# A change to a kernel

A Trainium2 kernel in Tile for eight cores. Each change is traced through the code before it is run; then its result is given, and at the end why.

## The inputs

From the reference program:

~~~python
kernel_name = 'mk_seq_preln_d2_jaxref_r8_4f5690'
~~~

The reference program's inputs, by name, type and shape, before any split over the cores:

~~~text
L0_attn_x: bfloat16 [4, 512, 256]
L0_attn_Wq: bfloat16 [256, 256]
L0_attn_bq: bfloat16 [256]
L0_attn_Wk: bfloat16 [256, 256]
L0_attn_bk: bfloat16 [256]
L0_attn_Wv: bfloat16 [256, 256]
L0_attn_bv: bfloat16 [256]
L0_attn_Wo: bfloat16 [256, 256]
L0_attn_bo: bfloat16 [256]
L0_ffn_router_w: bfloat16 [256, 64]
L0_ffn_router_bias: bfloat16 [64]
L0_ffn_wg: bfloat16 [64, 256, 64]
L0_ffn_wu: bfloat16 [64, 256, 64]
L0_ffn_wd: bfloat16 [64, 64, 256]
L0_ffn_swg: bfloat16 [2, 256, 256]
L0_ffn_swu: bfloat16 [2, 256, 256]
L0_ffn_swd: bfloat16 [2, 256, 256]
L1_attn_gamma: bfloat16 [256]
L1_attn_beta: bfloat16 [256]
L1_attn_W1: bfloat16 [128, 256]
L1_attn_b1: bfloat16 [128]
L1_attn_W2: bfloat16 [64, 128]
L1_attn_b2: bfloat16 [64]
L1_attn_W3: bfloat16 [1, 64]
L1_attn_b3: bfloat16 [1]
L1_attn_Wqkv: bfloat16 [192, 256]
L1_attn_bqkv: bfloat16 [192]
L1_attn_Wout: bfloat16 [256, 64]
L1_attn_bout: bfloat16 [256]
L1_ffn_weight: bfloat16 [256, 256]
L1_ffn_scale_weight: bfloat16 [256]
L1_ffn_bias: bfloat16 [256]
~~~

## The kernel

This version passes the check below. Parts that the changes do not touch are left out, as marked.

~~~python
import contextlib
import concourse.bass as bass
from concourse import mybir
BF = mybir.dt.bfloat16
F16 = mybir.dt.float16
F32 = mybir.dt.float32
I32 = mybir.dt.int32
ACT = mybir.ActivationFunctionType
OP = mybir.AluOpType
AX = mybir.AxisListType
GROUP = [list(range(8))]
NEG = -1.0e30
def input_shard_spec():
    return {"L0_attn_x": (("core_a", "core_b"), None, None)}
def kernel(tc, ins, outs):
# ... lines 16 to 19 left out
    partner = (pid // 2) * 2 + (1 - par)
    def mm(o, pairs, **kw):
        n = len(pairs)
        for i, (l, r) in enumerate(pairs):
            nc.tensor.matmul(o, l, r, start=(i == 0), stop=(i == n - 1), **kw)
    with tc.sbuf_pool(name="c", bufs=1) as C, tc.sbuf_pool(name="w", bufs=2) as W:
        mes = contextlib.ExitStack()
        M = mes.enter_context(tc.sbuf_pool(name="m", bufs=1))
        xin = ins["L0_attn_x"]
        x_sb = C.tile([128, 4, 256], BF, name="x_sb")
        wa = {n: M.tile([128, 2, 256], BF, name=f"wa_{n}") for n in "qkvo"}
        def ld(eng, o, i):
            eng.dma_start(out=o, in_=i)
        def row(n):
            return ins[n][:].rearrange("(o f) -> o f", o=1)
        def col(n):
            return ins[n][:].rearrange("(p o) -> p o", o=1)
        ld(nc.sync, x_sb[:, 0:2, :], xin[0, bass.ds(par * 256, 256), :].rearrange("(t p) f -> p t f", p=128))
        ld(nc.scalar, x_sb[:, 2:4, :], xin[0, bass.ds(256 - par * 256, 256), :].rearrange("(t p) f -> p t f", p=128))
        for n, e in zip("qkvo", (nc.sync, nc.scalar, nc.sync, nc.scalar)):
            ld(e, wa[n][:], ins[f"L0_attn_W{n}"][:, :].rearrange("(p k) f -> p k f", k=2))
        bqk = C.tile([128, 2, 2], BF, name="bqk")
        ld(nc.scalar, bqk[:, 0, :], ins["L0_attn_bq"][:].rearrange("(m p) -> p m", p=128))
        ld(nc.scalar, bqk[:, 1, :], ins["L0_attn_bk"][:].rearrange("(m p) -> p m", p=128))
        rows = C.tile([1, 4, 256], BF, name="rows")
        bvc = C.tile([128, 2], BF, name="bvc")
        ld(nc.sync, bvc[:], ins["L0_attn_bv"][:].rearrange("(p k) -> p k", k=2))
        ld(nc.sync, rows[:, 1, :], row("L0_attn_bo"))
        rw = C.tile([128, 2, 64], BF, name="rw")
        ld(nc.sync, rw[:], ins["L0_ffn_router_w"][:, :].rearrange("(p k) f -> p k f", k=2))
# ... lines 50 to 54 left out
        ld(nc.sync, SG[:].rearrange("p s k f -> p s (k f)"), ins["L0_ffn_swg"][:].rearrange("s (p k) f -> p s (k f)", k=2))
        ld(nc.sync, SU[:].rearrange("p s k f -> p s (k f)"), ins["L0_ffn_swu"][:].rearrange("s (p k) f -> p s (k f)", k=2))
        ld(nc.sync, SD[:], ins["L0_ffn_swd"][:].rearrange("s (m p) d -> p (s m) d", p=128))
# ... lines 58 to 60 left out
        w1n = C.tile([128, 256], BF, name="w1n")
        ld(nc.sync, w1n[:], ins["L1_attn_W1"][:, :])
        w2n = C.tile([64, 128], BF, name="w2n")
        ld(nc.sync, w2n[:], ins["L1_attn_W2"][:, :])
        wqn = C.tile([96, 2, 256], BF, name="wqn")
        ld(nc.sync, wqn[:], ins["L1_attn_Wqkv"][:, :].rearrange("(m p) f -> p m f", p=96))
        won = C.tile([128, 2, 64], BF, name="won")
        ld(nc.sync, won[:], ins["L1_attn_Wout"][:, :].rearrange("(m p) f -> p m f", p=128))
        wfn = C.tile([128, 2, 256], BF, name="wfn")
        ld(nc.sync, wfn[:], ins["L1_ffn_weight"][:, :].rearrange("(m p) f -> p m f", p=128))
        swt = C.tile([128, 2], BF, name="swt")
        ld(nc.sync, swt[:], ins["L1_ffn_scale_weight"][:].rearrange("(m p) -> p m", p=128))
# ... lines 73 to 75 left out
        ld(nc.sync, gb[:, 0, :], ins["L1_attn_gamma"][:].rearrange("(p k) -> p k", k=2))
        ld(nc.sync, gb[:, 1, :], ins["L1_attn_beta"][:].rearrange("(p k) -> p k", k=2))
# ... lines 78 to 81 left out
        for g in range(2):
            ld(nc.sync, b2[64 * g:64 * g + 64, :], col("L1_attn_b2"))
            ld(nc.sync, w3c[64 * g:64 * g + 64, :], ins["L1_attn_W3"][:, :].rearrange("o p -> p o"))
        b3 = C.tile([128, 1], BF, name="b3")
        ld(nc.sync, b3[:], row("L1_attn_b3").to_broadcast([128, 1]))
# ... lines 87 to 89 left out
        for c in range(4):
            e = slice(16 * c, 16 * c + 16)
            for wt, n in ((G, "L0_ffn_wg"), (U, "L0_ffn_wu")):
                stg = M.tile([128, 16, 2, 64], BF, name="stg", bufs=6)
                ld(nc.sync, stg[:].rearrange("p e k f -> p e (k f)"), ins[n][e].rearrange("e (p k) f -> p e (k f)", k=2))
                big.append((wt, e, stg))
            ld(nc.sync, D[:, 8 * c:8 * c + 8, :], ins["L0_ffn_wd"][e].rearrange("(a b) f d -> (b f) a d", b=2))
        kip = tc.keep_in_program_order
        def relayout(a, b):
            for wt, e, stg in big[a:b]:
                kip(nc.gpsimd.tensor_copy(wt[:, :, e, :], stg[:].rearrange("p e k f -> p k e f")))
        id32 = C.tile([128, 128], F32, name="id32")
        nc.gpsimd.memset(id32[:], 1.0)
        nc.gpsimd.affine_select(out=id32[:], in_=id32[:], pattern=[[-1, 128]], compare_op=OP.is_equal, fill=0.0, base=0, channel_multiplier=1)
        half = C.tile([128, 32], F32, name="half")
        nc.gpsimd.memset(half[:], 0.5)
        onec = C.tile([128, 1], F16, name="onec")
        nc.vector.memset(onec[:], 1.0)
        one32 = C.tile([128, 128], F32, name="one32")
        nc.vector.memset(one32[:], 1.0)
        phalf = C.tile([128, 4], F32, name="phalf")
        nc.gpsimd.memset(phalf[:], -0.5)
        id16 = C.tile([128, 128], F16, name="id16")
        nc.vector.tensor_copy(id16[:], id32[:])
        id2 = C.tile([128, 64], F16, name="id2")
        nc.vector.tensor_tensor(id2[:], id16[:, 0:64], id16[:, 64:128], op=OP.add)
        sel = M.tile([128, 64, 64], F16, name="sel")
        def sel_build(a, b):
            nc.scalar.copy(sel[:, a:b, :], id2[:, a:b, None].to_broadcast([128, b - a, 64]))
        sel_build(0, 32)
        idb = C.tile([128, 128], BF, name="idb")
        nc.vector.tensor_copy(idb[:], id32[:])
        idn = C.tile([128, 128], BF, name="idn")
# ... lines 123 to 128 stand in the diff
            st = W.tile([128, n, 6], F32, name=f"st_{name}")
            mv = W.tile([128, n, 2], F32, name=f"mv_{name}")
            rs = W.tile([128, n], F32, name=f"rs_{name}")
            for t in range(n):
                nc.vector.bn_stats(out=st[:, t, :], in_=src(t))
                nc.vector.bn_aggr(out=mv[:, t, :], in_=st[:, t, :])
            nc.gpsimd.tensor_scalar(rs[:], mv[:, :, 1], 1e-5, None, op0=OP.add)
            nc.gpsimd.tensor_tensor(rs[:], rs[:], phalf[:, :n], op=OP.pow)
            return mv, rs
        def ln_apply(o, src, mv, rs, t):
            nc.vector.tensor_scalar(o, src, mv[:, t, 0:1], rs[:, t:t + 1], op0=OP.subtract, op1=OP.mult)
        x1 = C.tile([128, 2, 256], F32, name="x1")
        xThi = C.tile([128, 2, 256], F16, name="xThi")
        xTlo = C.tile([128, 2, 256], BF, name="xTlo")
        combT = C.tile([128, 256], F16, name="combT")
        k4 = C.tile([128, 8, 512], F16, name="k4")
        q4 = C.tile([128, 8, 256], F16, name="q4")
        v4 = C.tile([128, 4, 32, 32], F16, name="v4")
        with tc.psum_pool(name="pa", bufs=2) as PA, tc.sbuf_pool(name="a", bufs=1) as A:
            wz = A.tile([128, 512], BF, name="wz")
            nc.vector.memset(wz[:], 0.0)
            pwz = PA.tile([128, 512], F32, name="pwz", tag="s", bufs=4)
            for _ in range(11):
# ... lines 152 to 156 left out
            for hf in range(2):
                mv, rs = ln_stats(lambda t: x_sb[:, 2 * hf + t, :], 2, "a")
                for t2 in range(2):
                    t = 2 * hf + t2
                    ln_apply(xn[:, t, :], x_sb[:, t, :], mv, rs, t2)
                    for k in range(2):
                        nc.tensor.transpose(pT[:, k, 128 * t:128 * t + 128], xn[:, t, k::2], id32[:])
                o = slice(256 * hf, 256 * hf + 256)
                nc.scalar.copy(aThi[:, :, o], pT[:, :, o])
# ... lines 166 to 177 left out
            def proj(m):
                pq = PA.tile([128, 512], F32, name="pq", tag="s", bufs=4)
                mm(pq[:, :256], [(wa["q"][:, k, 128 * m:128 * m + 128], a[:, k, 0:256]) for k in range(2) for a in (aThi, aTlo)])
                nc.vector.tensor_scalar(qT[:, m, :], pq[:, :256], bqk[:, 0, m:m + 1], 0.5, op0=OP.add, op1=OP.mult)
                pk = PA.tile([128, 512], F32, name="pk", tag="s", bufs=4)
                mm(pk[:], [(wa["k"][:, k, 128 * m:128 * m + 128], a[:, k, :]) for k in range(2) for a in (aThi, aTlo)])
                nc.scalar.activation(kT[:, m, :], pk[:], ACT.Identity, bias=bqk[:, 1, m:m + 1])
            def scores(t, m):
# ... lines 186 to 188 left out
                nc.vector.tensor_reduce(nmax[:, t, 2 * m:2 * m + 2], ps[:], axis=AX.X, op=OP.max, negate=True)
# ... lines 190 to 192 left out
            def vproj(t):
                pv = PA.tile([128, 512], F32, name="pv", tag="s", bufs=4)
                mm(pv[:, :256], [(a[:, k, 128 * t:128 * t + 128], wa["v"][:, k, :]) for k in range(2) for a in (aThi, aTlo)])
                nc.scalar.copy(vhi[:, t, :], pv[:, :256])
                nc.vector.tensor_tensor(vlo[:, t, :], pv[:, :256], vhi[:, t, :], op=OP.subtract)
            def ptrans(t, m):
                pt = PA.tile([128, 2, 4, 128], F16, name="pt", tag="s", bufs=4)
# ... lines 200 to 203 left out
            def avo(t):
                nc.vector.reciprocal(rinv[:, t, :], rsum[:, t, :])
                pf = PA.tile([128, 4, 64], F32, name="pf", tag="s", bufs=4)
                for h in range(4):
                    mm(pf[:, h, :], [(PT[t][:, h, j, :], v[:, j, 64 * h:64 * h + 64]) for j in range(4) for v in (vhi, vlo)])
                nc.vector.tensor_tensor(f32t[:, t, :].rearrange("p (h d) -> p h d", h=4), pf[:], rinv[:, t, :, None].to_broadcast([128, 4, 64]), op=OP.mult)
                pfT = PA.tile([128, 2, 128], F32, name="pfT", tag="s", bufs=4)
                for k in range(2):
                    nc.tensor.transpose(pfT[:, k, :], f32t[:, t, k::2], id32[:])
                fhi = W.tile([128, 2, 128], F16, name="fhi")
                flo = W.tile([128, 2, 128], BF, name="flo")
                nc.scalar.copy(fhi[:], pfT[:])
                nc.vector.tensor_tensor(flo[:], pfT[:], fhi[:], op=OP.subtract)
                po = PA.tile([128, 512], F32, name="po", tag="s", bufs=4)
                mm(po[:, :256], [(a[:, k, :], wa["o"][:, k, :]) for k in range(2) for a in (fhi, flo)])
                nc.vector.tensor_tensor(x1[:, t, :], po[:, :256], xb[:, t, :], op=OP.add)
            bvb = A.tile([128, 2, 128], BF, name="bvb")
            nc.vector.tensor_copy(bvb[:], bvc[:, :, None].to_broadcast([128, 2, 128]))
            pbo = PA.tile([128, 512], F32, name="pbo", tag="s", bufs=4)
# ... lines 223 to 225 left out
            mm(pbo[:, :256], [(bvb[:, k, :], wa["o"][:, k, :]) for k in range(2)] + [(ones[:, :128], rows[:, 1, :])])
            nc.vector.tensor_tensor(xb[:], x_sb[:, 0:2, :], pbo[:, None, 0:256].to_broadcast([128, 2, 256]), op=OP.add)
# ... lines 228 to 242 left out
            pT2 = PA.tile([128, 2, 256], F32, name="pT2", tag="s", bufs=4)
            prb = PA.tile([128, 512], F32, name="prb", tag="s", bufs=4)
            nc.tensor.matmul(prb[:, :64], ones[:, :128], rb_row[:], start=True, stop=True)
            rbb = A.tile([128, 64], F32, name="rbb")
            nc.vector.tensor_copy(rbb[:], prb[:, :64])
            for t in range(2):
                mv, rs = ln_stats(lambda _: x1[:, t, :], 1, "b")
                ln_apply(xn2[:, t, :], x1[:, t, :], mv, rs, 0)
                for k in range(2):
                    nc.tensor.transpose(pT2[:, k, 128 * t:128 * t + 128], xn2[:, t, k::2], id32[:])
                o = slice(128 * t, 128 * t + 128)
                nc.scalar.copy(xThi[:, :, o], pT2[:, :, o])
                nc.vector.tensor_tensor(xTlo[:, :, o], pT2[:, :, o], xThi[:, :, o], op=OP.subtract)
            relayout(3, 8)
            kip(nc.gpsimd.memset(k4[:], 1.0))
            kip(nc.gpsimd.memset(q4[:], 0.0))
            kip(nc.gpsimd.memset(v4[:], 0.0))
            kip(nc.gpsimd.memset(v4[:].rearrange("p j (r s) x -> p (j r) (s x)", r=4)[:, :, 2:2 + 35 * 7 + 1:35], 1.0))
            lgt = C.tile([128, 2, 64], F32, name="lgt")
            lb = C.tile([128, 2, 64], F32, name="lb")
            for t in range(2):
                pl = PA.tile([128, 512], F32, name="pl", tag="s", bufs=4)
                mm(pl[:, :64], [(a[:, k, 128 * t:128 * t + 128], rw[:, k, :]) for k in range(2) for a in (xThi, xTlo)])
                nm = W.tile([128, 1], F32, name="nm")
                nc.vector.tensor_reduce(nm[:], pl[:, :64], axis=AX.X, op=OP.max, negate=True)
                nc.scalar.activation(lgt[:, t, :], pl[:, :64], ACT.Exp, bias=nm[:])
                nc.vector.tensor_tensor(lb[:, t, :], pl[:, :64], rbb[:], op=OP.add)
            sel_build(32, 64)
        def top4(t):
# ... lines 272 to 274 left out
            nc.vector.scalar_tensor_tensor(cm[:], lb[:, t, :], m8[:, 3:4], lgt[:, t, :], op0=OP.is_ge, op1=OP.mult)
            cs = W.tile([128, 1], F32, name="cs")
            nc.vector.reduce_sum(cs[:], cm[:], axis=AX.X)
            nc.vector.reciprocal(cs[:], cs[:])
            nc.vector.tensor_scalar(cm[:], cm[:], cs[:], None, op0=OP.mult)
# ... lines 280 to 283 left out
        w1T = C.tile([128, 2, 128], F32, name="w1T")
# ... lines 285 to 288 left out
        bqe = C.tile([1, 192], F16, name="bqe")
        w2T = C.tile([128, 64], BF, name="w2T")
        wqkT = C.tile([128, 2, 128], F16, name="wqkT")
        wtT = C.tile([128, 2, 192], F16, name="wtT")
# ... lines 293 to 297 left out
        x2 = C.tile([128, 2, 256], F32, name="x2")
        with tc.psum_pool(name="pm", bufs=2, reuse_waits="tile") as PM, tc.psum_pool(name="pmo", bufs=1, reuse_waits="tile") as PMO, tc.sbuf_pool(name="ms", bufs=4, reuse_waits="tile") as MS:
# ... lines 300 to 302 left out
            def gu(un):
                pg = PM.tile([128, 2, 256], F32, name="pg")
                pu = PM.tile([128, 2, 256], F32, name="pu")
                for pd, S_, E_ in ((pg, SG, G), (pu, SU, U)):
                    for i in range(2):
# ... lines 308 to 312 left out
                        mm(pd[:, i, :], [(ws[k], xThi[:, k, :]) for k in range(2)])
                sg = MS.tile([128, 2, 256], F32, name="sg")
                anchor["act"] = nc.scalar.activation(sg[:], pg[:], ACT.Silu).ins
                return pu, sg
            def mul(un, pu, sg):
                if un < 2:
                    hh = MS.tile([128, 2, 256], F16, name="hh")
                    nc.vector.tensor_tensor(hh[:], pu[:], sg[:], op=OP.mult)
                    hhs[un] = hh
                else:
                    su = MS.tile([128, 2, 256], F32, name="su")
                    anchor["dve"] = nc.vector.tensor_tensor(su[:], pu[:], sg[:], op=OP.mult).ins
                    sus[un] = su
            def selm(un):
# ... lines 327 to 331 left out
                nc.vector.tensor_tensor(hh[:], pcb[:], sus[un][:], op=OP.mult)
                hhs[un] = hh
            def down(un):
                for i in range(2):
                    dw = SD[:, 2 * un + i, :] if un < 2 else D[:, 2 * (un - 2) + i, :]
                    for t in range(2):
                        anchor["pe"] = nc.tensor.matmul(acc[t][:, :256], hhs[un][:, i, 128 * t:128 * t + 128], dw, start=(un == 0 and i == 0), stop=(un == n_units - 1 and i == 1)).ins
            gb32 = C.tile([128, 2], F32, name="gb32")
            def prep():
# ... lines 341 to 345 left out
                for k in range(2):
                    nc.tensor.transpose(tp[:, 128 * k:128 * k + 128], w1n[:, k::2], idb[:])
# ... lines 348 to 353 left out
                for k in range(2):
                    nc.vector.tensor_scalar(w1T[:, k, :], tp[:, 128 * k:128 * k + 128], gb32[:, k:k + 1], None, op0=OP.mult)
                nc.scalar.copy(w2T[:], tp[:, 256:320])
                nc.scalar.copy(woT[:], tp[0:64, 768:1024])
                wraw = MS.tile([128, 2, 192], BF, name="wraw", bufs=1)
                for k in range(2):
                    nc.scalar.copy(wraw[:, k, :], tp[:, 384 + 192 * k:384 + 192 * k + 192])
                    nc.scalar.activation(wtT[:, k, :], wraw[:, k, :], ACT.Copy, scale=gb32[:, k:k + 1])
                    for i in range(2):
                        nc.vector.tensor_copy(wqkT[:, k, 64 * i:64 * i + 64].rearrange("p (r d s) -> p r d s", r=4, d=2),
                                              wtT[:, k, 64 * i:64 * i + 64].rearrange("p (r s d) -> p r d s", r=4, s=8))
                pbq = PM.tile([128, 512], F32, name="pbq", tag="pcb")
                mm(pbq[0:1, 0:192], [(gb[:, 1, k:k + 1], wraw[:, k, :]) for k in range(2)] + [(ones[:, 0:1], bqkv[:])])
                nc.vector.tensor_copy(bqe[:], pbq[0:1, 0:192])
                for i in range(2):
                    nc.vector.tensor_copy(bqkr[:, 64 * i:64 * i + 64].rearrange("p (r d s) -> p r d s", r=4, d=2),
                                          bqe[:, 64 * i:64 * i + 64].rearrange("p (r s d) -> p r d s", r=4, s=8))
                kh = wtT[:, :, 64:128].rearrange("p k (h d) -> p k h d", d=2)
                kb = bqe[:, 64:128].rearrange("p (h d) -> p h d", d=2)
                for d in range(2):
                    nc.scalar.copy(wksT[:, :, 32 * d:32 * d + 32], kh[:, :, :, d])
                    nc.scalar.copy(bks[:, 32 * d:32 * d + 32], kb[:, :, d])
                    op = (OP.add, OP.subtract)[d]
# ... lines 377 to 379 left out
                nc.tensor.matmul(pfb[:, 0:256], ones[:, :128], rows[:, 3, :], start=True, stop=True)
                nc.scalar.copy(fbb[:], pfb[:, 0:256])
                wfm = W.tile([128, 2], F32, name="wfm")
                for m in range(2):
                    nc.vector.tensor_scalar(wff[:, m, :], wfn[:, m, :], swt[:, m:m + 1], None, op0=OP.mult)
                    nc.vector.reduce_sum(wfm[:, m:m + 1], wff[:, m, :], axis=AX.X)
                nc.vector.tensor_scalar(wfm[:], wfm[:], 1.0 / 256, None, op0=OP.mult)
# ... lines 387 to 392 left out
                nc.scalar.copy(wfT[:].rearrange("p a b -> p (a b)"), tp2[:, 0:512])
            st = [gu(0), gu(1)]
            cs16 = []
            for t in range(2):
                cs16.append(top4(t))
                mul(t, *st[t])
            for t in range(2):
                pc = PM.tile([128, 1024], F16, name="pc", tag="pcb")
                nc.tensor.transpose(pc[:, :128], cs16[t][:].rearrange("p a b -> p (a b)"), id16[:])
                nc.vector.tensor_copy(combT[:, 128 * t:128 * t + 128], pc[:, :128])
            for un in range(2, n_units + 2):
                if un < n_units:
                    pu_sg = gu(un)
                if 3 <= un <= n_units:
                    selm(un - 1)
                down(un - 2)
                if un < n_units:
                    mul(un, *pu_sg)
                if un == 8:
                    with tc.issue_after(anchor["act"]), tc.issue_after(anchor["dve"]), tc.issue_after(anchor["pe"]):
                        prep()
            for t in range(2):
                nc.vector.tensor_tensor(x2[:, t, :], acc[t][:, :256], x1[:, t, :], op=OP.add)
        mes.close()
# ... lines 417 to 422 stand in the diff
        call = LC.tile([128, 512], F16, name="call")
        af = LC.tile([128, 256], F32, name="af")
        qk16 = LC.tile([128, 512], F16, name="qk16")
# ... lines 426 to 432 stand in the diff
            r2 = B.tile([128, 2, 2], F32, name="r2")
            pT3 = PB.tile([128, 2, 256], F32, name="pT3", tag="s")
            for t in range(2):
                nc.vector.bn_stats(out=st[:, t, :], in_=x2[:, t, :])
                nc.vector.bn_aggr(out=mv[:, t, :], in_=st[:, t, :])
            nc.vector.tensor_scalar(r2[:, 0, :], mv[:, :, 1], 1.0 + 1e-5, 1e-10, op0=OP.mult, op1=OP.add)
            nc.gpsimd.tensor_tensor(r2[:, 0, :], r2[:, 0, :], phalf[:, 0:2], op=OP.pow)
            nc.vector.tensor_scalar(r2[:, 1, :], mv[:, :, 1], 1e-5, None, op0=OP.add)
            kip(nc.gpsimd.tensor_tensor(r2[:, 1, :], r2[:, 1, :], phalf[:, 0:2], op=OP.pow))
            for t in range(2):
                nc.vector.tensor_scalar(xl[:, t, :], x2[:, t, :], mv[:, t, 0:1], r2[:, 0, t:t + 1], op0=OP.subtract, op1=OP.mult)
                for k in range(2):
                    nc.tensor.transpose(pT3[:, k, 128 * t:128 * t + 128], xl[:, t, k::2], id32[:])
# ... lines 446 to 452 stand in the diff
            with tc.collective(replica_groups=GROUP, shared_outs=[every_c[:], every_x[:]], sems=2) as cc:
                s0, s1 = cc.sems
                cc.remote_dma_broadcast_einops(every_c[:], call[:, 0:256], remote_sem=s0, repeat="R p f -> S p R f")
                cc.remote_dma_broadcast_einops(every_x[:], px[0][:], remote_sem=s1, repeat="R p f -> S p R f")
# ... lines 457 to 466 stand in the diff
            def av_tile(t, shape, dt, name):
                return P1.tile(shape, dt, name=name, tag="sim" if t else "av")
            tok = LC.tile([128, 4, 192], F32, name="tok")
            kmx = LC.tile([128, 2], F32, name="kmx")
            kdg = LC.tile([128, 2, 128], F32, name="kdg")
            mtab = LC.tile([128, 256], F32, name="mtab")
            qpn = LC.tile([128, 2, 2, 2, 32], F32, name="qpn")
# ... lines 474 to 489 stand in the diff
                nc.scalar.copy(qk16[:], pq[:])
                for r in range(4):
# ... lines 492 to 542 stand in the diff
                base = 128 * t + 2 * s
                def relu_pair(eng, c4, e, name, bufs):
# ... lines 545 to 556 stand in the diff
                    for e in range(2):
                        nc.tensor.matmul(pz[64 * e:64 * e + 64, ci, :], w2T[:], prq[(2 * cp + ci, e)][:], start=True, stop=True)
                nc.scalar.activation(zts[n // 2][:, 2 * cp:2 * cp + 2, :], pz[:], ACT.Relu, bias=b2[:])
            def third(n):
                if n % 2 == 0:
                    return
                t, s = n // 32, (n % 32) // 2
                if s == 0:
                    psims[t] = P1.tile([128, 512], F32, name="psim", tag="sim")
                for c4 in range(4):
                    nc.tensor.matmul(psims[t][32 * c4:32 * c4 + 32, :], w3big[:, 30 - 2 * s:62 - 2 * s], zts[n // 2][:, c4, :], start=(s == 0), stop=(s == 15), skip_group_check=True)
            def close(t):
                sim = L1.tile([128, 512], F32, name="sim")
                nc.vector.tensor_scalar(sim[:], psims[t][:], b3[:], None, op0=OP.add)
                dg = sim[:, 128 * t:128 * t + 128]
                nc.vector.tensor_tensor(dg, dg, notI[:], op=OP.mult)
                sims[t] = sim
            sels, unTs, slTs, okt = {}, {}, {}, LC.tile([128, 2, 32], F16, name="okt")
            def select(t):
                sim = sims[t]
                wk = L1.tile([128, 512], F32, name="wk")
                m8 = L1.tile([128, 7, 8], F32, name="m8")
                cur = sim
                for r in range(7):
                    nc.vector.max(out=m8[:, r, :], in_=cur[:])
                    yield
                    if r < 6:
                        nc.vector.match_replace(out=wk[:], in_to_replace=m8[:, r, :], in_values=cur[:], imm_value=-3.0e38)
                        cur = wk
                        yield
                sl = LC.tile([128, 512], BF, name=f"sl{t}")
                nc.vector.tensor_scalar(sl[:], sim[:], m8[:, 6, 2:3], None, op0=OP.is_ge)
                sels[t] = sl
                yield
            def flip(t):
                pmt = av_tile(t, [128, 1024], BF, "pmt")
                for j in range(4):
                    nc.tensor.transpose(pmt[:, 128 * j:128 * j + 128], sels[t][:, 128 * j:128 * j + 128], idb[:])
                slT = LC.tile([128, 4, 128], BF, name=f"slT{t}")
                nc.vector.tensor_copy(slT[:].rearrange("p a b -> p (a b)"), pmt[:, :512])
                slTs[t] = slT
            def inverse(t):
                unT = LC.tile([128, 4, 128], BF, name=f"unT{t}")
                nc.scalar.activation(unT[:], slTs[t][:], ACT.Identity, scale=-1.0, bias=1.0)
                unTs[t] = unT
            def true_shift(t):
                mask = L1.tile([128, 512], BF, name="mask")
                nc.vector.tensor_scalar(mask[:], sels[t][:], 1.0, -NEG, op0=OP.subtract, op1=OP.mult)
                mx = L1.tile([128, 4, 8], F32, name="mx")
                junk = L1.tile([128, 512], BF, name="junk")
                for s in range(8):
                    for rp in range(2):
                        pa = at_tile()
                        for ri in range(2):
                            r = 2 * rp + ri
                            nc.tensor.matmul(pa[:, ri, :], q4[32 * r:32 * r + 2, s, 128 * t:128 * t + 128], k4[32 * r:32 * r + 2, s, :], start=True, stop=True)
                        for ri in range(2):
                            r = 2 * rp + ri
                            nc.vector.tensor_tensor_reduce(out=junk[:], in0=pa[:, ri, :], in1=mask[:], scale=1.0, scalar=-3.0e38, op0=OP.add, op1=OP.max, accum_out=mx[:, r, s:s + 1])
# ... lines 616 to 622 stand in the diff
                        nc.tensor.matmul(pa[:, ri, :].rearrange("p (s i) -> p s i", s=4), idn[:], unTs[t][:, j, None, :].to_broadcast([128, 4, 128]), start=True, stop=False, skip_group_check=True)
                for si in range(4):
                    s = 4 * sh + si
# ... lines 626 to 637 stand in the diff
                    for r in range(4):
                        nc.tensor.matmul(pav[32 * r:32 * r + 32, :128], v4[:, j, 8 * r + 4 * sh + si, :], pes[r // 2][:, r % 2, si, :],
                                         start=first and si == 0, stop=last and si == 3, skip_group_check=True)
            order = [(j, sh) for j in range(4) for sh in range(2)]
            def finish(t, pav):
                avs = L1.tile([128, 128], F32, name="avs")
                nc.vector.tensor_copy(avs[:], pav[:, :128])
                pao = av_tile(t, [128, 512], F32, "pao")
                nc.tensor.transpose(pao[:, :128], avs[:], id32[:])
                yield
                pv3 = pao[:, :128].rearrange("p (r x) -> p r x", r=4)[:, :, 0:24].rearrange("p r (s d) -> p r s d", d=3)
                lsum = L1.tile([128, 4, 8], F32, name="lsum")
                nc.scalar.copy(lsum[:], pv3[:, :, :, 2])
                ri_ = L1.tile([128, 4, 8], F32, name="ri_")
                nc.vector.reciprocal(ri_[:], pv3[:, :, :, 2])
                ao = L1.tile([128, 4, 8, 2], F16, name="ao")
                nc.vector.tensor_tensor(ao[:], pv3[:, :, :, 0:2], ri_[:, :, :, None].to_broadcast([128, 4, 8, 2]), op=OP.mult)
                yield
                ok1 = L1.tile([128, 2, 32], F32, name="ok1")
# ... lines 657 to 659 left out
                nc.gpsimd.tensor_tensor(okt[:, t, :], ok1[:, 0, :], ok1[:, 1, :], op=OP.mult)
                pat = av_tile(t, [128, 1024], F16, "pat2")
# ... lines 662 to 664 left out
                yield
                pou = av_tile(t, [128, 512], F32, "pou")
                mm(pou[:, :256], [(aoT[:], woT[:]), (ones[:, :128], rows[:, 2, :])])
                x3 = L1.tile([128, 1, 256], F32, name="x3")
                nc.vector.tensor_tensor(x3[:, 0, :], pou[:, :256], res[:, t, :], op=OP.add)
                yield
                x3b = L1.tile([128, 256], F32, name="x3b")
                ptf = av_tile(t, [128, 512], F32, "ptf")
                for k in range(2):
                    nc.tensor.transpose(ptf[:, 128 * k:128 * k + 128], x3[:, 0, k::2], id32[:])
                mv, rs = ln_stats(lambda _: x3[:, 0, :], 1, "f")
                xfT = L1.tile([128, 2, 128], F16, name="xfT")
                nc.scalar.copy(xfT[:].rearrange("p a b -> p (a b)"), ptf[:, :256])
                nc.vector.tensor_tensor(x3b[:], x3[:, 0, :], fbb[:], op=OP.add)
                yield
                pfo = av_tile(t, [128, 512], F32, "pfo")
                mm(pfo[:, :256], [(xfT[:, k, :], wfT[:, k, :]) for k in range(2)])
                nc.vector.scalar_tensor_tensor(ysb[:, t, :], pfo[:, :256], rs[:, 0:1], x3b[:], op0=OP.mult, op1=OP.add)
            def run(g):
                for _ in g:
                    pass
            avq = {0: [], 1: []}
            pavs, navs = {}, {0: 0, 1: 0}
            def push(t, j, sh, rp, pe):
                avq[t].append((j, sh, rp, pe))
            def pop_av(t, keep=0):
                while len(avq[t]) - keep >= 2:
                    (j, sh, _, p0), (_, _, _, p1) = avq[t].pop(0), avq[t].pop(0)
                    if navs[t] == 0:
                        pavs[t] = av_tile(t, [128, 512], F32, "pav")
                    av(pavs[t], j, sh, [p0, p1], navs[t] == 0, navs[t] == 7)
                    navs[t] += 1
# ... lines 697 to 754 stand in the diff
            nc.tensor.matmul(pok[0:1, 0:64], onec[:], okt[:].rearrange("p t h -> p (t h)"), start=True, stop=True)
            bad = L1.tile([1, 1], F32, name="bad")
            nc.vector.reduce_sum(bad[:], pok[0:1, 0:64], axis=AX.X)
            badi = L1.tile([1, 1], I32, name="badi")
# ... lines 759 to 765 stand in the diff
                    for b in blocks:
                        push(t, *b, block(t, *b, True))
                        pop_av(t)
                    run(finish(t, pavs[t]))
            everys = [LC.tile([128, 8, 256], BF, name=f"every{t}") for t in range(2)]
            with tc.collective(replica_groups=GROUP, shared_outs=[e[:] for e in everys], sems=2) as cc:
                for t in range(2):
                    cc.remote_dma_broadcast_einops(everys[t][:], ysb[:, t, :], remote_sem=cc.sems[t], repeat="R p f -> S p R f")
                for t in range(2):
                    cc.wait_inc(cc.sems[t], 16, acquire=[everys[t][:]])
            ov = out.rearrange("b (h t p) f -> t p (b h) f", h=2, t=2)
            for t in range(2):
                (nc.sync, nc.scalar)[t].dma_start(out=ov[t], in_=everys[t][:])
        les.close()
~~~

## The check

Each version is built for the chip and then run in the instruction-level simulator with its race detector on. The run must end, and the outputs must be finite and agree with the reference within bounds. A version can fail by a data race, a semaphore race, a deadlock, NaN or inf, wrong values, a read of memory that it has not written, or a refusal by the build. The simulator fills memory that was never written with NaN and refuses most reads of bytes that still belong to an earlier tile. Tile gives a tile its slot at its first write; tiles of one tag take their slots in the order in which the code first writes them, while other ready work may be reordered; a deadlock over slots is found when the kernel is built.

## Change 1, to the kernel above

~~~diff
--- before.py
+++ after.py
@@ -123,6 +123,8 @@
         nc.vector.tensor_scalar(idn[:], id32[:], NEG, None, op0=OP.mult)
         notI = C.tile([128, 128], F32, name="notI")
         nc.vector.tensor_scalar(notI[:], id32[:], -1.0, 1.0, op0=OP.mult, op1=OP.add)
+        ones_w = C.tile([128, 512], BF, name="ones_w")
+        nc.vector.memset(ones_w[:], 1.0)
         ones = C.tile([1, 512], BF, name="ones")
         nc.vector.memset(ones[:], 1.0)
         def ln_stats(src, n, name):
@@ -417,6 +419,7 @@
         les = contextlib.ExitStack()
         LC = les.enter_context(tc.sbuf_pool(name="lc", bufs=1, reuse_waits="tile"))
         res = LC.tile([128, 2, 256], F32, name="res")
+        xi = LC.tile([128, 2, 256], F32, name="xi")
         px = [LC.tile([128, 512], F16, name=f"px{i}") for i in range(2)]
         every_c = LC.tile([128, 8, 256], F16, name="every_c")
         every_x = LC.tile([128, 8, 512], F16, name="every_x")
@@ -426,7 +429,6 @@
         ysb = LC.tile([128, 2, 256], BF, name="ysb")
         with tc.psum_pool(name="pb", bufs=2, reuse_waits="tile") as PB, tc.sbuf_pool(name="bs", bufs=1, reuse_waits="tile") as B:
             xl = B.tile([128, 2, 256], F32, name="xl")
-            xi = B.tile([128, 2, 256], F32, name="xi")
             xlT = B.tile([128, 2, 256], F32, name="xlT")
             st = B.tile([128, 2, 6], F32, name="st_x")
             mv = B.tile([128, 2, 2], F32, name="mv_x")
@@ -446,7 +448,12 @@
             nc.vector.tensor_copy(xlT[:, 0, :], pT3[:, 0, :])
             nc.scalar.copy(xlT[:, 1, :], pT3[:, 1, :])
             ph = PB.tile([128, 512], F32, name="ph", tag="s")
-            mm(ph[:, :256], [(w1T[:, k, :], xlT[:, k, :]) for k in range(2)])
+            for k in range(2):
+                hm = nc.tensor.matmul(ph[:, :256], w1T[:, k, :], xlT[:, k, :], start=(k == 0), stop=(k == 1)).ins
+            pwu = PB.tile([128, 512], F32, name="pwu", tag="u")
+            with tc.issue_after(hm):
+                for _ in range(7):
+                    nc.tensor.matmul(pwu[:], w1n[:, 0:128], ones_w[:], start=True, stop=True)
             nc.vector.tensor_scalar(call[:, 0:256], ph[:, :256], -1.0, None, op0=OP.mult)
             nc.scalar.activation(af[:], ph[:, :256], ACT.Identity, bias=b1[:])
             nc.scalar.copy(px[0][:], xlT[:].rearrange("p k n -> p (k n)"))
@@ -457,10 +464,8 @@
                 cc.wait_inc(s0, 16, acquire=[every_c[:]])
                 cc.wait_inc(s1, 16, acquire=[every_x[:]])
             nc.vector.tensor_copy(call[:, 256:512], every_c[:, bass.ds(partner, 1), :].rearrange("p o f -> p (o f)"))
-            nc.scalar.copy(px[1][:], every_x[:, bass.ds(partner, 1), :].rearrange("p o f -> p (o f)"))
             for t in range(2):
                 nc.vector.tensor_scalar(xi[:, t, :], x2[:, t, :], mv[:, t, 0:1], r2[:, 1, t:t + 1], op0=OP.subtract, op1=OP.mult)
-            kip(nc.gpsimd.tensor_tensor(res[:], x2[:], xi[:], op=OP.add))
         with tc.psum_pool(name="p1", bufs=1, reuse_waits="tile") as P1, tc.sbuf_pool(name="ls", bufs=3, reuse_waits="tile") as LS, tc.sbuf_pool(name="l1", bufs=2, reuse_waits="tile") as L1:
             def at_tile():
                 return P1.tile([128, 2, 512], F32, name="pat", tag="at", bufs=3)
@@ -474,16 +479,23 @@
             qab = LC.tile([128, 2, 2, 32], F32, name="qab")
             alf = LC.tile([128, 2, 8, 32], F32, name="alf")
             obd = LC.tile([128, 3, 64], F32, name="obd")
-            def put_shift(ts, src):
+            def put_ps(ts, src):
+                pm = kvs["pm"] = av_tile(ts[0], [128, 512], F32, "pm4")
+                nc.tensor.transpose(pm[0:32 * len(ts), 0:128], src, id32[:])
+            def put_wr(ts):
                 n = 32 * len(ts)
-                pm = av_tile(ts[0], [128, 512], F32, "pm4")
-                nc.tensor.transpose(pm[0:n, 0:128], src, id32[:])
                 mT = L1.tile([64, 128], F16, name="mT")
-                nc.vector.tensor_copy(mT[0:n, :], pm[0:n, 0:128])
+                nc.vector.tensor_copy(mT[0:n, :], kvs["pm"][0:n, 0:128])
                 for i, t in enumerate(ts):
                     for r in range(4):
                         nc.sync.dma_start(out=q4[32 * r + 2:32 * r + 3, :, 128 * t:128 * t + 128], in_=mT[32 * i + 8 * r:32 * i + 8 * r + 8, :])
-            def qkv():
+            def put_shift(ts, src):
+                put_ps(ts, src)
+                put_wr(ts)
+            kvs = {}
+            def kv_start():
+                nc.scalar.copy(px[1][:], every_x[:, bass.ds(partner, 1), :].rearrange("p o f -> p (o f)"))
+            def kv_qk():
                 pq = av_tile(0, [128, 512], F32, "pqk")
                 for hf in range(2):
                     mm(pq[:, 256 * hf:256 * hf + 256], [(wqkT[:, k, :], px[hf][:, 256 * k:256 * k + 256]) for k in range(2)] + [(bqkr[:], ones[:, 0:256])])
@@ -492,51 +504,54 @@
                     for d in range(2):
                         nc.sync.dma_start(out=q4[32 * r + d:32 * r + d + 1, :, :], in_=qk16[16 * r + 8 * d:16 * r + 8 * d + 8, 0:256])
                         nc.sync.dma_start(out=k4[32 * r + d:32 * r + d + 1, :, :], in_=qk16[64 + 16 * r + 8 * d:64 + 16 * r + 8 * d + 8, :])
-                psk = av_tile(0, [128, 512], F32, "psk")
+            def kv_ks():
+                psk = kvs["psk"] = av_tile(0, [128, 512], F32, "psk")
                 for hf in range(2):
                     mm(psk[:, 256 * hf:256 * hf + 256], [(wksT[:, k, :], px[hf][:, 256 * k:256 * k + 256]) for k in range(2)] + [(bks[:], ones[:, 0:256])])
-                nc.vector.tensor_reduce(kmx[:, 0:1], psk[:], axis=AX.X, op=OP.max)
-                nc.vector.tensor_reduce(kmx[:, 1:2], psk[:], axis=AX.X, op=OP.min, negate=True)
-                yield
-                for j in range(4):
-                    pv = av_tile(0, [128, 512], F32, "pv4")
-                    mm(pv[:, :192], [(px[j // 2][:, 256 * k + 128 * (j % 2):256 * k + 128 * (j % 2) + 128], wtT[:, k, :]) for k in range(2)] + [(ones[:, :128], bqe[:])])
-                    nc.scalar.copy(tok[:, j, :], pv[:, :192])
-                    yield
+            def kv_mx():
+                nc.vector.tensor_reduce(kmx[:, 0:1], kvs["psk"][:], axis=AX.X, op=OP.max)
+                nc.vector.tensor_reduce(kmx[:, 1:2], kvs["psk"][:], axis=AX.X, op=OP.min, negate=True)
+            def kv_tok(h):
+                pv = av_tile(0, [128, 2, 192], F32, "pv4")
+                for j in (2 * h, 2 * h + 1):
+                    mm(pv[:, j % 2, :], [(px[h][:, 256 * k + 128 * (j % 2):256 * k + 128 * (j % 2) + 128], wtT[:, k, :]) for k in range(2)] + [(ones[:, :128], bqe[:])])
+                nc.scalar.copy(tok[:, 2 * h:2 * h + 2, :], pv[:])
+            def kv_dg():
                 for i in range(2):
                     nc.scalar.activation(kdg[:, i, :], id32[:], ACT.Copy, scale=kmx[:, i:i + 1])
+            def kv_tab():
                 pkb = av_tile(0, [128, 512], F32, "pkb")
                 nc.tensor.matmul(pkb[:, 0:256], one32[:], kdg[:].rearrange("p a b -> p (a b)"), start=True, stop=True)
                 nc.scalar.copy(mtab[:], pkb[:, 0:256])
-                yield
+            def kv_v():
                 vs = tok[:, :, 128:192].rearrange("p j (r s d) -> p j r s d", r=4, d=2)
                 for d in range(2):
                     for j in range(4):
-                        nc.gpsimd.tensor_copy(v4[:, j].rearrange("p (r s) x -> p r (s x)", r=4)[:, :, d:d + 35 * 7 + 1:35], vs[:, j, :, :, d])
-                yield
+                        kip(nc.gpsimd.tensor_copy(v4[:, j].rearrange("p (r s) x -> p r (s x)", r=4)[:, :, d:d + 35 * 7 + 1:35], vs[:, j, :, :, d]))
+            def kv_q():
                 qv = tok[:, 0:2, 0:64].rearrange("p t (h d) -> p t d h", d=2)
                 nc.vector.tensor_scalar(qpn[:, 0], qv, 0.0, None, op0=OP.max)
                 nc.vector.tensor_scalar(qpn[:, 1], qv, -1.0, 0.0, op0=OP.mult, op1=OP.max)
                 for d in range(2):
                     nc.vector.tensor_tensor(qab[:, :, d, :], qpn[:, 0, :, 1 - d, :], qpn[:, 1, :, 1 - d, :], op=OP.add)
-                yield
+            def kv_a():
                 for g in range(2):
                     nc.vector.tensor_tensor(alf[:, :, 4 * g:4 * g + 2, :], qpn[:, g], qab[:], op=OP.subtract)
                 rem = alf[:].rearrange("p t (g e) h -> p t g (e h)", g=2)[:, :, :, 0:64]
                 nc.vector.tensor_scalar(rem, rem, 0.0, None, op0=OP.max)
-                yield
+            def kv_b():
                 for slot, g0, g1 in ((2, 0, 0), (3, 0, 1), (6, 1, 1), (7, 1, 0)):
                     nc.vector.tensor_tensor(alf[:, :, slot, :], qpn[:, g0, :, 0, :], qpn[:, g1, :, 1, :], op=OP.min)
-                yield
+            def kv_c():
                 af2 = alf[:].rearrange("p t d h -> p t (d h)")
                 nc.vector.tensor_tensor(af2, af2, mtab[:, None, :].to_broadcast([128, 2, 256]), op=OP.mult)
-                yield
+            def kv_d():
                 nc.vector.tensor_reduce(obd[:, 0, :].rearrange("p (t h) -> p t h", t=2), alf[:].rearrange("p t d h -> p t h d"), axis=AX.X, op=OP.add)
                 nc.vector.tensor_scalar(obd[:, 1, :], obd[:, 0, :], -0.63, None, op0=OP.mult)
                 nc.vector.tensor_scalar(obd[:, 2, :], obd[:, 0, :], -1.0, 80.0 / 0.7071067811865476, op0=OP.mult, op1=OP.add)
                 nc.vector.tensor_tensor(obd[:, 0, :], obd[:, 1, :], obd[:, 2, :], op=OP.min)
-                put_shift(range(2), obd[:, 0, :])
-                yield
+            kv_at = {3: [kv_start], 7: [kv_qk], 11: [kv_ks], 15: [kv_mx], 16: [lambda: kv_tok(0)], 18: [kv_dg], 20: [lambda: kv_tok(1)],
+                     22: [kv_q], 23: [kv_a], 24: [kv_tab, kv_v, kv_b], 28: [kv_c], 29: [kv_d], 30: [lambda: put_ps(range(2), obd[:, 0, :])], 34: [lambda: put_wr(range(2))]}
             zts, psims, sims, prq = {}, {}, {}, {}
             def half(n):
                 t, s, cp = n // 32, (n % 32) // 2, n % 2
@@ -545,12 +560,14 @@
                     pr = LS.tile([128, 512], F16, name=name, bufs=bufs)
                     eng.tensor_scalar(pr[:], call[:], af[:, base + 32 * c4 + e:base + 32 * c4 + e + 1], 0.0, op0=OP.add, op1=OP.max)
                     prq[(c4, e)] = pr
+                pool = n // 2 not in (0, 1, 2, 12)
                 if cp == 0:
                     zts[n // 2] = LS.tile([128, 4, 512], F16, name="zt", bufs=4)
-                    relu_pair(nc.gpsimd, 3, 1, "prp", 4)
+                    if pool:
+                        relu_pair(nc.gpsimd, 3, 1, "prp", 4)
                 for c4 in (2 * cp, 2 * cp + 1):
                     for e in range(2):
-                        if (c4, e) != (3, 1):
+                        if (c4, e) != (3, 1) or not pool:
                             relu_pair(nc.vector, c4, e, "pr", 12)
                 pz = at_tile()
                 for ci in range(2):
@@ -616,7 +633,7 @@
                 mxn = L1.tile([128, 32], F32, name="mxn")
                 nc.vector.tensor_scalar(mxn[:], mx[:].rearrange("p a b -> p (a b)"), -1.0, None, op0=OP.mult)
                 put_shift([t], mxn[:])
-            def block(t, j, sh, rp, masked):
+            def block(t, j, sh, rp, masked, keep=False):
                 pa = at_tile()
                 if masked:
                     for ri in range(2):
@@ -626,12 +643,12 @@
                     for ri in range(2):
                         r = 2 * rp + ri
                         nc.tensor.matmul(pa[:, ri, 128 * si:128 * si + 128], k4[32 * r:32 * r + 3, s, 128 * j:128 * j + 128], q4[32 * r:32 * r + 3, s, 128 * t:128 * t + 128], start=not masked, stop=True, skip_group_check=True)
-                pe = LS.tile([128, 2, 4, 128], BF, name="pe" if masked else "pel", bufs=4 if masked else 10)
+                pe = LS.tile([128, 2, 4, 128], BF, name="pel" if keep else "pe", bufs=10 if keep else 6)
                 nc.scalar.activation(pe[:].rearrange("p a b c -> p (a b c)"), pa[:].rearrange("p a b -> p (a b)"), ACT.Exp, scale=0.7071067811865476)
                 return pe
-            def post(t, j, pe):
-                pm_ = LS.tile([128, 2, 4, 128], BF, name="pem", bufs=4)
-                nc.vector.tensor_tensor(pm_[:].rearrange("p a b c -> p (a b) c"), pe[:].rearrange("p a b c -> p (a b) c"), slTs[t][:, j, None, :].to_broadcast([128, 8, 128]), op=OP.mult)
+            def post(t, j, pe, eng=None):
+                pm_ = LS.tile([128, 2, 4, 128], BF, name="pem", bufs=6)
+                (eng or nc.vector).tensor_tensor(pm_[:].rearrange("p a b c -> p (a b) c"), pe[:].rearrange("p a b c -> p (a b) c"), slTs[t][:, j, None, :].to_broadcast([128, 8, 128]), op=OP.mult)
                 return pm_
             def av(pav, j, sh, pes, first, last):
                 for si in range(4):
@@ -697,58 +714,62 @@
             blocks = [(j, sh, rp) for j, sh in order for rp in range(2)]
             E_ = mybir.EngineType
             with tc.manual_schedule(engines={E_.PE, E_.Activation, E_.DVE}):
-                kv, s0, s1 = qkv(), select(0), select(1)
-                early, b0 = [], list(blocks)
-                b1_ = list(blocks)
-                EARLY = {35, 36, 38, 40, 41, 43, 45, 47}
-                MASKED = {53, 56, 59, 62}
+                s0, s1 = select(0), select(1)
+                early, b0, b1_ = [], list(blocks), list(blocks)
+                EARLY = {37, 38, 39, 40, 42, 43, 44, 46, 47, 48}
+                POSTED = {53, 55, 56, 58, 60, 61}
                 for n in range(64):
                     half(n)
                     if n >= 2:
                         third(n - 2)
-                    if 4 <= n < 32:
-                        next(kv, None)
+                    for f in kv_at.get(n, ()):
+                        f()
                     if n == 34:
                         close(0)
+                    if n == 40:
+                        kip(nc.gpsimd.tensor_tensor(res[:], x2[:], xi[:], op=OP.add))
                     if 35 <= n < 49:
                         next(s0, None)
                     if n == 50:
                         flip(0)
-                    if n == 51:
+                    if n == 52:
                         inverse(0)
                     if n in EARLY:
                         b = b1_.pop(0)
-                        early.append((b, block(1, *b, False)))
-                    if n in MASKED:
+                        early.append((b, block(1, *b, False, True)))
+                    if n in POSTED:
                         b = b0.pop(0)
-                        push(0, *b, block(0, *b, True))
+                        push(0, *b, post(0, b[0], block(0, *b, False)))
+                    if n in (59, 62):
+                        pop_av(0)
                 third(62)
+                b = b0.pop(0)
+                push(0, *b, block(0, *b, True))
                 third(63)
-                pop_av(0)
                 close(1)
                 run(s1)
                 while b0:
                     b = b0.pop(0)
                     push(0, *b, block(0, *b, True))
                     pop_av(0, 2)
-                b = b1_.pop(0)
-                early.append((b, block(1, *b, False)))
+                flip(1)
+                inverse(1)
                 pop_av(0)
-                b = b1_.pop(0)
-                early.append((b, block(1, *b, False)))
-                flip(1)
+                pw = [(b, post(1, b[0], pe, nc.gpsimd)) for b, pe in early[8:]]
                 f0 = finish(0, pavs[0])
-                while early or b1_:
+                next(f0)
+                late = []
+                for i in range(8):
+                    b, pe = early[i]
+                    push(1, *b, post(1, b[0], pe))
                     if b1_:
                         b = b1_.pop(0)
-                        early.append((b, block(1, *b, False)))
-                    for _ in range(2):
-                        if early:
-                            b, pe = early.pop(0)
-                            push(1, *b, post(1, b[0], pe))
+                        late.append((b, block(1, *b, True)))
+                    pop_av(1, 1)
                     next(f0, None)
-                    pop_av(1, 2)
                 run(f0)
+                for b, pe in late + pw:
+                    push(1, *b, pe)
                 pop_av(1)
                 run(finish(1, pavs[1]))
             pok = av_tile(0, [128, 512], F32, "pok")
@@ -759,7 +780,6 @@
             nc.vector.tensor_scalar(badi[:], bad[:], 8192.0, None, op0=OP.is_lt)
             flag = nc.values_load(badi[:], min_val=0, max_val=1)
             with tc.If(flag > 0):
-                inverse(1)
                 for t in range(2):
                     true_shift(t)
                     navs[t] = 0
~~~

### Trace

1. Hunks in order.
 - C gains `ones_w` [128,512] BF, memset on vector.
 - `xi` moves from pool B to LC.
 - The `ph` matmuls are unrolled to keep `hm`. Seven matmuls write a new PSUM tile `pwu`, tag "u", in PB.
 - The px[1] copy moves to `kv_start`, and the `res` add moves to n == 40.
 - `put_shift` splits into `put_ps` and `put_wr`.
 - Generator `qkv` becomes functions placed by `kv_at`. `pv4` becomes [128,2,192].
 - `half` gives relu pair (3,1) to DVE when n//2 is 0, 1, 2 or 12.
 - Tag "pe" gets bufs 6, "pel" stays at 10 under `keep`, "pem" goes 4 to 6. `post` may run on GpSimd.
 - The main schedule is rewritten, and `inverse(1)` moves out of the If.

2. Warm-up. `nc.tensor.matmul(pwu[:], w1n[:, 0:128], ones_w[:], start=True, stop=True)` has K=128 BF on both sides, M=128 and 512 fp32 columns, which is one bank. The Trainium skill's PSUM page allows exactly one bank per matmul. `w1n` is loaded by DMA and `ones_w` by its memset. PB holds "s" and "u" at two one-bank buffers each, so 4 of 8 banks. Every repeat starts its own group and nothing reads `pwu`. `hm` is a PE instruction taken with `.ins`, as the anchors are. The unrolled `ph` keeps start at k=0 and stop at k=1.

3. Do the moved reads outlive their sources? `xi` is still computed inside B's scope from `mv` and `r2`, and it now lives in LC. The add at n=40 reads `x2` (C) and `xi` (LC) on GpSimd, SBUF only. `res` is first read in `finish`, called after the loop. `every_x` is in LC, acquired by `cc.wait_inc(s1, 16, acquire=[every_x[:]])` before `kv_start` at n=3. px[1] is first used at n=7 in `kv_qk`. These close.

4. The one-slot "av" tag, in program order up to pav: pqk (7, copied by ACT at 7), psk (11, reduced at 15), pv4 (16), pv4 (20), pkb (24), pm4 (written 30, read 34), pmt (50), pav (59). No other av tile is written between psk and its reduction, or between 30 and 34. PE, ACT and DVE are in manual order, so each new writer follows the last reader in code and no wait points backwards.
 `pv4` takes 2*192*4 = 1536 bytes, one bank. Does the second half's start damage the first? It clears bits, not data, and the first group is already complete. Shapes match `tok[:, 2 * h:2 * h + 2, :]`.

5. Order of the kv values. kmx at 15, kdg at 18, mtab at 24, and `kv_c` reads mtab at 28. `kv_q` at 22 reads tok rows 0:2, written at 16. `kv_v` at 24 reads all of tok, finished at 20. qab and qpn precede `kv_a` (23), `kv_b` (24), `kv_c` (28) and `kv_d` (29). `put_ps` at 30 reads obd[:,0]. `put_wr` at 34 issues DMAs to q4 row 2, and the first block that reads row 2 is n=37. Tile orders it behind them. `kvs` is bound before any call.

6. `half`. With pool false, cp=0 writes (0,0),(0,1),(1,0),(1,1). cp=1 writes (2,0),(2,1),(3,0) and then (3,1), because `or not pool` admits it. The matmul for (3,1) is in cp=1, after that write. With pool true, GpSimd writes it at cp=0. Every prq key is fresh.

7. The "sim" slot. psim 0 is first written by `third(1)` at n=3; its last add is `third(31)` at n=33. `close(0)` reads at 34. psim 1 starts with `third(33)` at n=35. `third(63)`, then `close(1)`, `run(s1)`, `flip(1)`: pmt takes sim after close's read, and pav for t=1 follows the slT copy. `select(0)` needs 7+6+1 = 14 steps, and 35..48 gives 14, so sels[0] exists for `flip(0)` at 50.

8. Block pairing, t=0. Six POSTED blocks are pushed at 53, 55, 56, 58, 60, 61, after slT at 50. At 59 four are queued, so two pairs pop; at 62 one more. One masked block is pushed after the loop with unT from 52, then nine more. Keep=2 leaves two for the final `pop_av(0)`. Pairs: 3+5 = 8, so the first has navs 0 and the last has 7. Order in b0 keeps rp 0 and rp 1 together.

9. Pairing, t=1. EARLY has 10 entries, filling exactly 10 "pel" slots. Six blocks remain and become `late`. Early 0..7 are pushed; with keep=1, pops come at i=2, 4, 6, leaving two. Adding six late and two pw makes ten, five pairs. Total 8 again. Late pairs are (10,11),(12,13),(14,15), and pw is (8,9). Summation order alone differs.

10. Can "pem" deadlock? pw takes two slots before early[0] and holds them to the end. With six slots, four serve the loop. At i=2, three posts are live, plus two, making five; the pop then queues the AV of early 0 and 1. At i=3 the sixth slot serves, and at i=4 the post waits only for that AV, which precedes it on PE. A strict rotation would instead make early[4] wait for pw[0], whose AV comes after it. Tile's allocator takes slots from a free pool, so that cycle does not form.

11. Can "pe" deadlock? `late` holds six, all six slots. All t=0 pe tiles are consumed by the `pop_av(0)` issued before the loop, and no other pe is opened before late drains. PE needs an "at" slot freed by the ACT exp, and ACT needs those earlier AVs. No cycle.

12. Posted numerics. Unmasked scores go through exp with the shift in q4 row 2, from the min of two bounds. The term `80.0 / 0.7071067811865476` caps the scaled exponent near 80 if obd bounds the score, which is finite in BF. Multiplying by 0/1 slT gives what masking gives. GpSimd's `post` reads only SBUF BF tiles, legal there.

13. The If branch. `unTs[1]` now comes from `inverse(1)` before the loop, so masked blocks in the branch still find both unT tiles. avq is empty and navs is reset.

14. Space. In the late phase growth is 1024 + 2048 + 2*2048 + 2*2048 = 11264 bytes. LS is 4096+12288+16384+12288+20480+12288 = 77824. LC's printed tiles sum to 46496. L1 is about 21.8 KB over two buffers. Printed C tiles plus modest allowances for unseen ones come to 49 to 56 KB, with W near 4 KB. G, U and D are declared in left-out lines; in C the earlier version could not have fit, so M is taken. The total is about 199 to 206 KB (thousand bytes) against about 212,800 bytes. An exact total cannot be formed, but it falls below the limit.

15. Weighing. No fault was found. The riskiest new accesses are the held pw tiles in "pem", closed by free-pool slots and `pop_av(1, 1)`, and the SBUF growth, which the estimate fits with several KB to spare. Pairing, tag order and first writes all close. The forecast is a pass.

Verdict before the run: it passes the check (chance of passing: 84 in 100).

### Result

The version passed the check.

## Why change 1 passed

A near version deadlocked:

~~~text
concourse.bass_interp.DeadlockException: Deadlock detected!
Tile prp_2554 (needed by I-2555, InstTensorScalarPtr from kernel.py::561) is waiting for a slot of tag 'prp' (without tag= or offset=, a tile's tag is its name) of pool 'ls' (bufs=4); all of that tag's slots are held by prp_2324, prp_2370, prp_2416, prp_2495.
Tile pel_2319 (needed by I-2320, InstActivation from kernel.py::647) is waiting for a slot of tag 'pel' (without tag= or offset=, a tile's tag is its name) of pool 'ls' (bufs=10); all of that tag's slots are held by pel_1923, pel_1952, pel_1980, pel_2010, pel_2056, pel_2084, pel_2113, pel_2159, pel_2187, pel_2217.
[cut]
~~~

From that version to this one:

~~~diff
--- before.py
+++ after.py
@@ -634,5 +634,5 @@
                 nc.vector.tensor_scalar(mxn[:], mx[:].rearrange("p a b -> p (a b)"), -1.0, None, op0=OP.mult)
                 put_shift([t], mxn[:])
-            def block(t, j, sh, rp, masked):
+            def block(t, j, sh, rp, masked, keep=False):
                 pa = at_tile()
                 if masked:
@@ -644,5 +644,5 @@
                         r = 2 * rp + ri
                         nc.tensor.matmul(pa[:, ri, 128 * si:128 * si + 128], k4[32 * r:32 * r + 3, s, 128 * j:128 * j + 128], q4[32 * r:32 * r + 3, s, 128 * t:128 * t + 128], start=not masked, stop=True, skip_group_check=True)
-                pe = LS.tile([128, 2, 4, 128], BF, name="pe" if masked else "pel", bufs=6 if masked else 10)
+                pe = LS.tile([128, 2, 4, 128], BF, name="pel" if keep else "pe", bufs=10 if keep else 6)
                 nc.scalar.activation(pe[:].rearrange("p a b c -> p (a b c)"), pa[:].rearrange("p a b -> p (a b)"), ACT.Exp, scale=0.7071067811865476)
                 return pe
@@ -737,5 +737,5 @@
                     if n in EARLY:
                         b = b1_.pop(0)
-                        early.append((b, block(1, *b, False)))
+                        early.append((b, block(1, *b, False, True)))
                     if n in POSTED:
                         b = b0.pop(0)
~~~

The easiest place to break is the slot count of "pel" against the manual order. `EARLY` has ten values, and each calls `early.append((b, block(1, *b, False, True)))`, so ten tiles take the tag's ten slots. They are not released until the posts after the t=0 tail read them.

The line that keeps this right is `name="pel" if keep else "pe", bufs=10 if keep else 6`. The POSTED blocks call `post(0, b[0], block(0, *b, False))` without `keep`, so they use "pe", whose six slots are freed by each post and AV.

In the near version the name depended on `masked`, so a POSTED block, being unmasked, also asked for "pel". The message shows pel_2319 waiting at the Exp activation while ten pel tiles hold every slot. Six POSTED values follow the last `EARLY` value, 48, so the eleventh "pel" tile is likely the one for n=53. The holders are freed only by the t=1 posts, on DVE or GpSimd. Those posts read `slTs[1]`, which `flip(1)` writes later in the manual order of PE and DVE, so they cannot run first. The stalled ACT and matmul stream likely keeps the relu pairs' readers from freeing prp, hence prp_2554 waiting too.

The rule comes from the message: a tag's tile waits until one of its `bufs` slots is released.

The trace in hindsight. The forecast was right. The deciding points are in steps 8 and 9: "filling exactly 10 "pel" slots" is a correct recount, and steps 10 and 11 carry the slot argument on to "pem" and "pe". The trace never said in words that POSTED blocks use "pe".

Step 11 reaches the right end: 16 blocks minus ten early leaves six, so `late` fills the six "pe" slots at i=5, and no other pe is opened before late drains. It is loose in one place: the POSTED pe tiles are read by their posts, and most masked ones by the `pop_av(0, 2)` calls, so the last `pop_av(0)` does not consume all of the t=0 pe tiles itself. No number changes.

Step 10's free-pool claim and step 14's total rested on the allocator and left-out declarations. The pass settles that the build found room and no slot cycle. It settles nothing about the chip.

To carry over. When a manual schedule holds tiles of a tag across a long stretch, count every caller that takes that tag against its `bufs`, and check that short-lived tiles drawn in between use another tag or still have free slots in that one.
